# Embedding rows of six of the 1000-row tables fetched by one-hot matmul in place of indirect DMA, with features reordered and buffers aliased to save space

A Trainium2 kernel in raw Bass, reviewed for correctness before it was run.

## The reference

~~~python
import numpy as np
import jax
import jax.numpy as jnp
def _softmax(x, axis=-1):
    return jax.nn.softmax(x, axis=axis)
def _gelu(x):
    return jax.nn.gelu(x, approximate=True)
def _silu(x):
    return jax.nn.silu(x)
def _sigmoid(x):
    return jax.nn.sigmoid(x)
def _layernorm(x, axis=-1, eps=1e-05):
    m = jnp.mean(x, axis=axis, keepdims=True)
    v = jnp.var(x, axis=axis, keepdims=True)
    return (x - m) / jnp.sqrt(v + eps)
def _scatter_add(tgt, idx, src, axis=0):
    return tgt.at[idx].add(src)
def _segment_sum(src, seg, n):
    return jax.ops.segment_sum(src, seg, n)
kernel_name = 'mk_dlrm_tower_d1_rec_r8_0fd68d'
def setup_inputs(seed: int=0):
    np.random.seed(seed)
    _w = jnp.asarray
    def _rec_inputs():
        import jax
        import jax.numpy as jnp
        _tk = jax.random.key(seed)
        dense_ctx = jax.random.normal(jax.random.fold_in(_tk, 190), (512, 16), jnp.float32)
        ids = jnp.stack([jax.random.randint(jax.random.fold_in(_tk, 200 + f), (512,), 0, v, jnp.int32) for f, v in enumerate([1000, 1000, 1000, 12500, 125000, 12500, 12500, 1250, 12500, 12500, 12500, 12500, 12500, 12500, 125000, 1000, 1000, 12500, 1250, 12500, 1250, 12500, 12500, 1250, 12500, 1000, 1000, 1000, 1000, 1000, 12500, 12500])], axis=1)
        tbl_0 = 0.05 * jax.random.normal(jax.random.fold_in(_tk, 500 + 0), (1000, 64), jnp.float32)
        tbl_1 = 0.05 * jax.random.normal(jax.random.fold_in(_tk, 500 + 1), (1000, 64), jnp.float32)
        tbl_2 = 0.05 * jax.random.normal(jax.random.fold_in(_tk, 500 + 2), (1000, 64), jnp.float32)
        tbl_3 = 0.05 * jax.random.normal(jax.random.fold_in(_tk, 500 + 3), (12500, 64), jnp.float32)
        tbl_4 = 0.05 * jax.random.normal(jax.random.fold_in(_tk, 500 + 4), (125000, 64), jnp.float32)
        tbl_5 = 0.05 * jax.random.normal(jax.random.fold_in(_tk, 500 + 5), (12500, 64), jnp.float32)
        tbl_6 = 0.05 * jax.random.normal(jax.random.fold_in(_tk, 500 + 6), (12500, 64), jnp.float32)
        tbl_7 = 0.05 * jax.random.normal(jax.random.fold_in(_tk, 500 + 7), (1250, 64), jnp.float32)
        tbl_8 = 0.05 * jax.random.normal(jax.random.fold_in(_tk, 500 + 8), (12500, 64), jnp.float32)
        tbl_9 = 0.05 * jax.random.normal(jax.random.fold_in(_tk, 500 + 9), (12500, 64), jnp.float32)
        tbl_10 = 0.05 * jax.random.normal(jax.random.fold_in(_tk, 500 + 10), (12500, 64), jnp.float32)
        tbl_11 = 0.05 * jax.random.normal(jax.random.fold_in(_tk, 500 + 11), (12500, 64), jnp.float32)
        tbl_12 = 0.05 * jax.random.normal(jax.random.fold_in(_tk, 500 + 12), (12500, 64), jnp.float32)
        tbl_13 = 0.05 * jax.random.normal(jax.random.fold_in(_tk, 500 + 13), (12500, 64), jnp.float32)
        tbl_14 = 0.05 * jax.random.normal(jax.random.fold_in(_tk, 500 + 14), (125000, 64), jnp.float32)
        tbl_15 = 0.05 * jax.random.normal(jax.random.fold_in(_tk, 500 + 15), (1000, 64), jnp.float32)
        tbl_16 = 0.05 * jax.random.normal(jax.random.fold_in(_tk, 500 + 16), (1000, 64), jnp.float32)
        tbl_17 = 0.05 * jax.random.normal(jax.random.fold_in(_tk, 500 + 17), (12500, 64), jnp.float32)
        tbl_18 = 0.05 * jax.random.normal(jax.random.fold_in(_tk, 500 + 18), (1250, 64), jnp.float32)
        tbl_19 = 0.05 * jax.random.normal(jax.random.fold_in(_tk, 500 + 19), (12500, 64), jnp.float32)
        tbl_20 = 0.05 * jax.random.normal(jax.random.fold_in(_tk, 500 + 20), (1250, 64), jnp.float32)
        tbl_21 = 0.05 * jax.random.normal(jax.random.fold_in(_tk, 500 + 21), (12500, 64), jnp.float32)
        tbl_22 = 0.05 * jax.random.normal(jax.random.fold_in(_tk, 500 + 22), (12500, 64), jnp.float32)
        tbl_23 = 0.05 * jax.random.normal(jax.random.fold_in(_tk, 500 + 23), (1250, 64), jnp.float32)
        tbl_24 = 0.05 * jax.random.normal(jax.random.fold_in(_tk, 500 + 24), (12500, 64), jnp.float32)
        tbl_25 = 0.05 * jax.random.normal(jax.random.fold_in(_tk, 500 + 25), (1000, 64), jnp.float32)
        tbl_26 = 0.05 * jax.random.normal(jax.random.fold_in(_tk, 500 + 26), (1000, 64), jnp.float32)
        tbl_27 = 0.05 * jax.random.normal(jax.random.fold_in(_tk, 500 + 27), (1000, 64), jnp.float32)
        tbl_28 = 0.05 * jax.random.normal(jax.random.fold_in(_tk, 500 + 28), (1000, 64), jnp.float32)
        tbl_29 = 0.05 * jax.random.normal(jax.random.fold_in(_tk, 500 + 29), (1000, 64), jnp.float32)
        tbl_30 = 0.05 * jax.random.normal(jax.random.fold_in(_tk, 500 + 30), (12500, 64), jnp.float32)
        tbl_31 = 0.05 * jax.random.normal(jax.random.fold_in(_tk, 500 + 31), (12500, 64), jnp.float32)
        _rk = jax.random.fold_in(_tk, 7)
        W_top1 = 0.0441942 * jax.random.normal(jax.random.fold_in(_tk, 801), (512, 512), jnp.float32)
        W_top2 = 0.0441942 * jax.random.normal(jax.random.fold_in(_tk, 802), (512, 256), jnp.float32)
        W_top3 = 0.0625 * jax.random.normal(jax.random.fold_in(_tk, 803), (256, 1), jnp.float32)
        b_top1 = jnp.zeros((512,), jnp.float32)
        b_top2 = jnp.zeros((256,), jnp.float32)
        return (dense_ctx, ids, tbl_0, tbl_1, tbl_2, tbl_3, tbl_4, tbl_5, tbl_6, tbl_7, tbl_8, tbl_9, tbl_10, tbl_11, tbl_12, tbl_13, tbl_14, tbl_15, tbl_16, tbl_17, tbl_18, tbl_19, tbl_20, tbl_21, tbl_22, tbl_23, tbl_24, tbl_25, tbl_26, tbl_27, tbl_28, tbl_29, tbl_30, tbl_31, W_top1, b_top1, W_top2, b_top2, W_top3)
    dense_ctx, ids, tbl_0, tbl_1, tbl_2, tbl_3, tbl_4, tbl_5, tbl_6, tbl_7, tbl_8, tbl_9, tbl_10, tbl_11, tbl_12, tbl_13, tbl_14, tbl_15, tbl_16, tbl_17, tbl_18, tbl_19, tbl_20, tbl_21, tbl_22, tbl_23, tbl_24, tbl_25, tbl_26, tbl_27, tbl_28, tbl_29, tbl_30, tbl_31, W_top1, b_top1, W_top2, b_top2, W_top3 = _rec_inputs()
    def _L0_rec_setup():
        import jax, jax.numpy as jnp
        import numpy as np
        B, F, E = (512, 32, 64)
        P = F * (F - 1) // 2
        key = jax.random.key(seed)
        k1, k2 = jax.random.split(key)
        x = jax.random.normal(k1, (B, F, E), dtype=jnp.float32)
        kernel = jax.random.normal(k2, (E, P, E), dtype=jnp.float32) * 0.05
        return {'x': x, 'kernel': kernel}
    _L0_rec_all = _L0_rec_setup()
    _L0_rec_in = {k: v for k, v in _L0_rec_all.items() if k in ('kernel',)}
    del _L0_rec_all
    return {'dense_ctx': dense_ctx, 'ids': ids, 'tbl_0': tbl_0, 'tbl_1': tbl_1, 'tbl_2': tbl_2, 'tbl_3': tbl_3, 'tbl_4': tbl_4, 'tbl_5': tbl_5, 'tbl_6': tbl_6, 'tbl_7': tbl_7, 'tbl_8': tbl_8, 'tbl_9': tbl_9, 'tbl_10': tbl_10, 'tbl_11': tbl_11, 'tbl_12': tbl_12, 'tbl_13': tbl_13, 'tbl_14': tbl_14, 'tbl_15': tbl_15, 'tbl_16': tbl_16, 'tbl_17': tbl_17, 'tbl_18': tbl_18, 'tbl_19': tbl_19, 'tbl_20': tbl_20, 'tbl_21': tbl_21, 'tbl_22': tbl_22, 'tbl_23': tbl_23, 'tbl_24': tbl_24, 'tbl_25': tbl_25, 'tbl_26': tbl_26, 'tbl_27': tbl_27, 'tbl_28': tbl_28, 'tbl_29': tbl_29, 'tbl_30': tbl_30, 'tbl_31': tbl_31, 'W_top1': W_top1, 'b_top1': b_top1, 'W_top2': W_top2, 'b_top2': b_top2, 'W_top3': W_top3, 'L0_rec_kernel': _L0_rec_in['kernel']}
def reference(dense_ctx, ids, tbl_0, tbl_1, tbl_2, tbl_3, tbl_4, tbl_5, tbl_6, tbl_7, tbl_8, tbl_9, tbl_10, tbl_11, tbl_12, tbl_13, tbl_14, tbl_15, tbl_16, tbl_17, tbl_18, tbl_19, tbl_20, tbl_21, tbl_22, tbl_23, tbl_24, tbl_25, tbl_26, tbl_27, tbl_28, tbl_29, tbl_30, tbl_31, W_top1, b_top1, W_top2, b_top2, W_top3, L0_rec_kernel):
    import jax
    import jax.numpy as jnp
    def _L0_rec_ref(x, kernel):
        import jax, jax.numpy as jnp
        import numpy as np
        B, F, E = (512, 32, 64)
        P = F * (F - 1) // 2
        nf = x.shape[1]
        row_idx, col_idx = np.triu_indices(nf, k=1)
        p = x[:, row_idx, :]
        q = x[:, col_idx, :]
        kp = jnp.einsum('bpe,fpe,bpf->bp', p, kernel, q)
        return kp
    e = jnp.stack([tbl_0[ids[:, 0]], tbl_1[ids[:, 1]], tbl_2[ids[:, 2]], tbl_3[ids[:, 3]], tbl_4[ids[:, 4]], tbl_5[ids[:, 5]], tbl_6[ids[:, 6]], tbl_7[ids[:, 7]], tbl_8[ids[:, 8]], tbl_9[ids[:, 9]], tbl_10[ids[:, 10]], tbl_11[ids[:, 11]], tbl_12[ids[:, 12]], tbl_13[ids[:, 13]], tbl_14[ids[:, 14]], tbl_15[ids[:, 15]], tbl_16[ids[:, 16]], tbl_17[ids[:, 17]], tbl_18[ids[:, 18]], tbl_19[ids[:, 19]], tbl_20[ids[:, 20]], tbl_21[ids[:, 21]], tbl_22[ids[:, 22]], tbl_23[ids[:, 23]], tbl_24[ids[:, 24]], tbl_25[ids[:, 25]], tbl_26[ids[:, 26]], tbl_27[ids[:, 27]], tbl_28[ids[:, 28]], tbl_29[ids[:, 29]], tbl_30[ids[:, 30]], tbl_31[ids[:, 31]]], axis=1)
    z = _L0_rec_ref(e, L0_rec_kernel)
    z = z.reshape(z.shape[0], -1)
    h = jnp.concatenate([z, dense_ctx], axis=1)
    h = jnp.maximum(h @ W_top1 + b_top1, 0.0)
    h = jnp.maximum(h @ W_top2 + b_top2, 0.0)
    y = h @ W_top3
    return y
_drawn_inputs = setup_inputs
def setup_inputs(seed=0):
    import zlib
    import numpy as np
    out = dict(_drawn_inputs(seed))
    spreads = {'b_top1': (0.0, 0.1), 'b_top2': (0.0, 0.1)}
    factors = {'tbl_0': 6.746,
     'tbl_1': 5.893,
     'tbl_2': 5.925,
     'tbl_3': 5.853,
     'tbl_4': 5.194,
     'tbl_5': 6.216,
     'tbl_6': 5.859,
     'tbl_7': 5.251,
     'tbl_8': 5.98,
     'tbl_9': 5.444,
     'tbl_10': 5.938,
     'tbl_11': 5.458,
     'tbl_12': 5.264,
     'tbl_13': 5.552,
     'tbl_14': 5.982,
     'tbl_15': 5.631,
     'tbl_16': 5.246,
     'tbl_17': 6.087,
     'tbl_18': 5.357,
     'tbl_19': 5.809,
     'tbl_20': 5.676,
     'tbl_21': 5.964,
     'tbl_22': 6.061,
     'tbl_23': 6.043,
     'tbl_24': 6.093,
     'tbl_25': 5.235,
     'tbl_26': 6.184,
     'tbl_27': 5.743,
     'tbl_28': 6.133,
     'tbl_29': 5.895,
     'tbl_30': 6.028,
     'tbl_31': 6.563}
    for name, (base, spread) in spreads.items():
        noise = np.random.default_rng([zlib.crc32(name.encode()), seed]).standard_normal(out[name].shape)
        drawn = base * np.exp(spread * noise) if base else spread * noise
        out[name] = jnp.asarray(drawn.astype(out[name].dtype))
    for name, factor in factors.items():
        out[name] = (out[name] * factor).astype(out[name].dtype)
    return out
~~~

## The kernel before

This version passed the check below.

~~~python
import concourse.bass as bass
from concourse import mybir
from contextlib import ExitStack
F32 = mybir.dt.float32
F32R = mybir.dt.float32r
I32 = mybir.dt.int32
MULT = mybir.AluOpType.mult
ADD = mybir.AluOpType.add
SUB = mybir.AluOpType.subtract
NOT_EQUAL = mybir.AluOpType.not_equal
COPY = mybir.ActivationFunctionType.Copy
RELU = mybir.ActivationFunctionType.Relu
P = 128
FEATURES, EMB, BATCH = 32, 64, 512
BTILES = BATCH // P
COUPLES = FEATURES // 2
TILES = [(j, m) for j in range(1, FEATURES) for m in range((j + 1) // 2)]
NTILES = len(TILES)
ROUND = 4
ROUNDS = NTILES // ROUND
CHUNK = 16
CHUNKS = NTILES // CHUNK
CHUNK_ROUNDS = CHUNK // ROUND
BLOCK_ROUNDS = P // (2 * ROUND)
BLOCKS = ROUNDS // BLOCK_ROUNDS
STRIP = 32
PAIRS = FEATURES * (FEATURES - 1) // 2
DENSE = 16
H1, H2 = 512, 256
H1T, H2T = H1 // P, H2 // P
X_SLOTS = 3
M_SLOTS = 3
K_SLOTS = 3
PROD_SLOTS = 5
BIL_SLOTS = 3
def first_tile(couple):
    return couple * couple
def couple_round(couple):
    if couple == 0:
        return 0
    start, end = first_tile(couple - 1), first_tile(couple)
    return min(end // ROUND, max(-(-start // ROUND) + 1, (end - 12) // ROUND))
def chunk_round(q):
    return max(0, CHUNK_ROUNDS * q - 5)
def high_round(q):
    return max(0, chunk_round(q) - 3)
def z_row(tile, second):
    r = tile // ROUND
    return r // BLOCK_ROUNDS, STRIP * (tile % ROUND) + 2 * (r % BLOCK_ROUNDS) + second
def build(nc, ids, tables, kpairs, dense_rows, w1, b1, w2, b2, w3, out):
    couples_at, chunks_at, high_at = {}, {}, {}
    for k in range(COUPLES):
        couples_at.setdefault(couple_round(k), []).append(k)
    for q in range(CHUNKS):
        chunks_at.setdefault(chunk_round(q), []).append(q)
        high_at.setdefault(high_round(q), []).append(q)
    ctx = ExitStack()
    with ctx:
        def sb(name, shape, dt=F32):
            return ctx.enter_context(nc.sbuf_tensor(name, shape, dt))
        def sem(name):
            return ctx.enter_context(nc.semaphore(name))
        ids_sb = sb("ids_sb", [P, BTILES, FEATURES], I32)
        x_rows = sb("x_rows", [P, X_SLOTS, BTILES, 2 * EMB])
        ident = sb("ident", [P, P])
        x_t = sb("x_t", [P, COUPLES, BATCH])
        x_split = sb("x_split", [P, 2, 2, BATCH], F32R)
        moving = sb("moving", [P, M_SLOTS, 2, 2, BATCH], F32R)
        k_raw = sb("k_raw", [P, 2, CHUNK // 2 * P])
        k_split = sb("k_split", [P, 2, 2, CHUNK // 2 * P], F32R)
        k_st = sb("k_st", [P, K_SLOTS, CHUNK, P], F32R)
        prod = sb("prod", [P, PROD_SLOTS, 2, BATCH])
        pick = sb("pick", [P, 2 * STRIP - 2])
        z_t = sb("z_t", [P, BLOCKS, BATCH])
        dense_sb = sb("dense_sb", [P, BLOCKS, BATCH])
        w1_sb = sb("w1_sb", [P, BLOCKS, H1])
        b1_sb = sb("b1_sb", [P, H1T])
        w2_sb = sb("w2_sb", [P, H1T, H2])
        b2_sb = sb("b2_sb", [P, H2T])
        w3_sb = sb("w3_sb", [P, H2T])
        h1_t = sb("h1_t", [P, H1T, BATCH])
        h2_t = sb("h2_t", [P, H2T, BATCH])
        y_sb = sb("y_sb", [1, BATCH])
        bil = ctx.enter_context(nc.psum_tensor("bil", [P, BIL_SLOTS, 2, BATCH], F32))
        z_ps = ctx.enter_context(nc.psum_tensor("z_ps", [P, BATCH], F32))
        t_ps = ctx.enter_context(nc.psum_tensor("t_ps", [P, BATCH], F32))
        ids_in = sem("ids_in")
        weights_in = sem("weights_in")
        zeroed = sem("zeroed")
        pick_zeroed = sem("pick_zeroed")
        ident_ready = sem("ident_ready")
        pick_ready = sem("pick_ready")
        gathered = [sem(f"gathered{i}") for i in range(X_SLOTS)]
        transposed = sem("transposed")
        x_high = sem("x_high")
        x_ready = sem("x_ready")
        x_low = sem("x_low")
        moving_ready = sem("moving_ready")
        k_in = [sem(f"k_in{i}") for i in range(2)]
        k_high = sem("k_high")
        k_low = sem("k_low")
        k_placed = [sem(f"k_placed{i}") for i in range(K_SLOTS)]
        bil_done = sem("bil_done")
        prod_done = sem("prod_done")
        summed = sem("summed")
        z_copied = sem("z_copied")
        h1_sum = sem("h1_sum")
        h1_ready = sem("h1_ready")
        h2_sum = sem("h2_sum")
        h2_ready = sem("h2_ready")
        y_sum = sem("y_sum")
        y_ready = sem("y_ready")
        y_out = sem("y_out")
        block = ctx.enter_context(nc.Block())
        @block.gpsimd
        def _(pool):
            pool.wait_ge(zeroed, 1)
            nc.gpsimd.affine_select(out=ident[:, :], in_=ident[:, :], compare_op=NOT_EQUAL, fill=1.0,
                                    base=0, pattern=[[-1, P]], channel_multiplier=1).then_inc(ident_ready, 1)
            pool.wait_ge(ids_in, 16)
            for k in range(COUPLES):
                if k >= X_SLOTS:
                    pool.wait_ge(transposed, k - X_SLOTS + 1)
                for half in range(2):
                    for c in range(BTILES):
                        nc.gpsimd.indirect_dma_start(
                            x_rows[:, k % X_SLOTS, c, half * EMB:(half + 1) * EMB], None, tables[2 * k + half],
                            bass.IndirectOffsetOnAxis(ap=ids_sb[:, c, 2 * k + half:2 * k + half + 1], axis=0),
                        ).then_inc(gathered[k % X_SLOTS], 16)
        @block.sync
        def _(sp):
            sp.dma_start(ids_sb[:, :, :], ids).then_inc(ids_in, 16)
            for q in range(2):
                sp.dma_start(k_raw[:, q, :], kpairs[q, :, :]).then_inc(k_in[q], 16)
            for dst, src in ((dense_sb[:, :, :], dense_rows), (w1_sb[:, :, :], w1),
                             (b1_sb[:, :], b1), (w2_sb[:, :, :], w2), (b2_sb[:, :], b2), (w3_sb[:, :], w3)):
                sp.dma_start(dst, src).then_inc(weights_in, 16)
            half = CHUNK // 2
            for q in range(CHUNKS):
                sp.wait_ge(k_high, q + 1)
                sp.wait_ge(k_low, q + 1)
                if q + 2 < CHUNKS:
                    sp.dma_start(k_raw[:, q % 2, :], kpairs[q + 2, :, :]).then_inc(k_in[q % 2], 16)
                if q >= K_SLOTS:
                    sp.wait_ge(bil_done, (q - K_SLOTS + 1) * CHUNK // 2)
                for tiles in range(2):
                    for part in range(2):
                        sp.dma_start(
                            k_st[part * EMB:(part + 1) * EMB, q % K_SLOTS, tiles * half:(tiles + 1) * half, :].bitcast(F32),
                            k_split[tiles * EMB:(tiles + 1) * EMB, q % 2, part, :].bitcast(F32).rearrange(
                                "p (t n) -> p t n", t=half),
                        ).then_inc(k_placed[q % K_SLOTS], 16)
            sp.wait_ge(y_ready, 1)
            sp.dma_start(out, y_sb[:, :]).then_inc(y_out, 16)
            sp.wait_ge(y_out, 16)
        @block.scalar
        def _(act):
            def split_k(q):
                act.wait_ge(k_in[q % 2], 16 * (q // 2 + 1))
                if q >= 2:
                    act.wait_ge(k_placed[(q - 2) % K_SLOTS], 64 * ((q - 2) // K_SLOTS + 1))
                nc.scalar.activation(k_split[:, q % 2, 0, :], k_raw[:, q % 2, :], COPY).then_inc(k_high, 1)
            def prepare_x(k):
                act.wait_ge(transposed, k + 1)
                s = k % 2
                if k >= 2:
                    act.wait_ge(x_low, k - 1)
                nc.scalar.activation(x_split[:, s, 0, :], t_ps[:, :], COPY).then_inc(x_high, 1)
                if k >= M_SLOTS:
                    act.wait_ge(bil_done, (first_tile(k - M_SLOTS + 1) - 1) // 2 + 1)
                for feature in range(2):
                    rows = slice(feature * EMB, (feature + 1) * EMB)
                    for part in range(2):
                        if part == 0:
                            act.wait_ge(x_high, k + 1)
                        else:
                            act.wait_ge(x_low, k + 1)
                        for copy in range(2):
                            last = nc.scalar.activation(
                                moving[copy * EMB:(copy + 1) * EMB, k % M_SLOTS, feature, part, :],
                                x_split[rows, s, part, :].bitcast(F32), COPY)
                    last.then_inc(moving_ready, 1)
                    if feature == 0:
                        nc.scalar.activation(x_t[:, k, :], t_ps[:, :], COPY).then_inc(x_ready, 1)
            for r in range(ROUNDS):
                for q in high_at.get(r, []):
                    split_k(q)
                for k in couples_at.get(r, []):
                    prepare_x(k)
            act.wait_ge(weights_in, 16 * 6)
            for n in range(H1T):
                act.wait_ge(h1_sum, n + 1)
                nc.scalar.activation(h1_t[:, n, :], bil[:, n // 2, n % 2, :], RELU,
                                     bias=b1_sb[:, n:n + 1]).then_inc(h1_ready, 1)
            for n in range(H2T):
                act.wait_ge(h2_sum, n + 1)
                nc.scalar.activation(h2_t[:, n, :], bil[:, 2, n, :], RELU, bias=b2_sb[:, n:n + 1]).then_inc(h2_ready, 1)
            act.wait_ge(y_sum, 1)
            nc.scalar.activation(y_sb[:, :], t_ps[0:1, :], COPY).then_inc(y_ready, 1)
        @block.vector
        def _(dve):
            nc.vector.memset(ident[:, :], 0.0).then_inc(zeroed, 1)
            nc.vector.memset(pick[:, :], 0.0).then_inc(pick_zeroed, 1)
            dve.wait_ge(pick_zeroed, 1)
            nc.vector.memset(pick[0:EMB, STRIP - 2:STRIP - 1], 1.0)
            nc.vector.memset(pick[EMB:P, STRIP - 1:STRIP], 1.0).then_inc(pick_ready, 1)
            def split_k(q):
                dve.wait_ge(k_high, q + 1)
                nc.vector.tensor_tensor(k_split[:, q % 2, 1, :], k_raw[:, q % 2, :],
                                        k_split[:, q % 2, 0, :].bitcast(F32), SUB).then_inc(k_low, 1)
            def split_x(k):
                s = k % 2
                dve.wait_ge(x_high, k + 1)
                if k >= 2:
                    dve.wait_ge(moving_ready, 2 * (k - 1))
                nc.vector.tensor_tensor(x_split[:, s, 1, :], t_ps[:, :],
                                        x_split[:, s, 0, :].bitcast(F32), SUB).then_inc(x_low, 1)
            starts = {first_tile(m + 1) - 1 for m in range(COUPLES)}
            def multiply(g):
                dve.wait_ge(bil_done, g + 1)
                if g >= PROD_SLOTS:
                    dve.wait_ge(summed, (g - PROD_SLOTS) // 2 + 1)
                if 2 * g in starts or 2 * g + 1 in starts:
                    dve.wait_ge(x_ready, max(TILES[2 * g][1], TILES[2 * g + 1][1]) + 1)
                ma, mb = TILES[2 * g][1], TILES[2 * g + 1][1]
                if mb == ma + 1:
                    nc.vector.tensor_tensor(prod[:, g % PROD_SLOTS, :, :], bil[:, g % BIL_SLOTS, :, :],
                                            x_t[:, ma:ma + 2, :], MULT).then_inc(prod_done, 1)
                else:
                    nc.vector.tensor_tensor(prod[:, g % PROD_SLOTS, 0, :], bil[:, g % BIL_SLOTS, 0, :],
                                            x_t[:, ma, :], MULT)
                    nc.vector.tensor_tensor(prod[:, g % PROD_SLOTS, 1, :], bil[:, g % BIL_SLOTS, 1, :],
                                            x_t[:, mb, :], MULT).then_inc(prod_done, 1)
            def finish_block(g):
                dve.wait_ge(summed, BLOCK_ROUNDS * (g + 1))
                if g == 0:
                    dve.wait_ge(weights_in, 16 * 6)
                nc.vector.tensor_tensor(z_t[:, g, :], z_ps[:, :], dense_sb[:, g, :], ADD).then_inc(z_copied, 1)
            for r in range(ROUNDS):
                for q in chunks_at.get(r, []):
                    split_k(q)
                early = [k for k in couples_at.get(r, []) if first_tile(k) // ROUND <= r]
                for k in early:
                    split_x(k)
                multiply(2 * r)
                if r % BLOCK_ROUNDS == 1 and r > 1:
                    finish_block(r // BLOCK_ROUNDS - 1)
                for k in couples_at.get(r, []):
                    if k not in early:
                        split_x(k)
                multiply(2 * r + 1)
            finish_block(BLOCKS - 1)
        @block.tensor
        def _(pe):
            def transpose(k):
                slot = k % X_SLOTS
                pe.wait_ge(gathered[slot], 16 * 2 * BTILES * (k // X_SLOTS + 1))
                if k >= 1:
                    pe.wait_ge(x_ready, k)
                    pe.wait_ge(x_low, k)
                for c in range(BTILES):
                    last = nc.tensor.transpose(t_ps[:, c * P:(c + 1) * P], x_rows[:, slot, c, :], ident[:, :])
                last.then_inc(transposed, 1)
            def contract(g):
                if g >= BIL_SLOTS:
                    pe.wait_ge(prod_done, g - BIL_SLOTS + 1)
                for t in range(2):
                    tile = 2 * g + t
                    j = TILES[tile][0]
                    for part in range(2):
                        last = nc.tensor.matmul(
                            bil[:, g % BIL_SLOTS, t, :], k_st[:, tile // CHUNK % K_SLOTS, tile % CHUNK, :],
                            moving[:, j // 2 % M_SLOTS, j % 2, part, :], start=(part == 0), stop=(part == 1))
                last.then_inc(bil_done, 1)
            def sum_round(r):
                g, s = r // BLOCK_ROUNDS, r % BLOCK_ROUNDS
                pe.wait_ge(prod_done, 2 * r + 2)
                if s == 0 and g >= 1:
                    pe.wait_ge(z_copied, g)
                for c in range(ROUND):
                    last = nc.tensor.matmul(
                        z_ps[c * STRIP:(c + 1) * STRIP, :],
                        pick[:, STRIP - 2 - 2 * s:2 * STRIP - 2 - 2 * s],
                        prod[:, (2 * r + c // 2) % PROD_SLOTS, c % 2, :],
                        start=(s == 0), stop=(s == BLOCK_ROUNDS - 1), tile_position=(0, c * STRIP))
                last.then_inc(summed, 1)
            pe.wait_ge(ident_ready, 1)
            pe.wait_ge(pick_ready, 1)
            ready = 0
            for r in range(ROUNDS):
                for k in couples_at.get(r, []):
                    transpose(k)
                if r % CHUNK_ROUNDS == 0:
                    q = r // CHUNK_ROUNDS
                    pe.wait_ge(k_placed[q % K_SLOTS], 64 * (q // K_SLOTS + 1))
                for g in (2 * r, 2 * r + 1):
                    need = max(TILES[2 * g][0], TILES[2 * g + 1][0]) + 1
                    if need > ready:
                        pe.wait_ge(moving_ready, need)
                        ready = need
                    contract(g)
                if r >= 1:
                    sum_round(r - 1)
            sum_round(ROUNDS - 1)
            pe.wait_ge(weights_in, 16 * 6)
            pe.wait_ge(z_copied, BLOCKS - 1)
            for n in range(H1T):
                cols = slice(n * P, (n + 1) * P)
                for g in range(BLOCKS - 1):
                    nc.tensor.matmul(bil[:, n // 2, n % 2, :], w1_sb[:, g, cols], z_t[:, g, :],
                                     start=(g == 0), stop=False)
            pe.wait_ge(z_copied, BLOCKS)
            for n in range(H1T):
                nc.tensor.matmul(bil[:, n // 2, n % 2, :], w1_sb[:, BLOCKS - 1, n * P:(n + 1) * P],
                                 z_t[:, BLOCKS - 1, :], start=False, stop=True).then_inc(h1_sum, 1)
            for n in range(H1T):
                pe.wait_ge(h1_ready, n + 1)
                for m in range(H2T):
                    last = nc.tensor.matmul(bil[:, 2, m, :], w2_sb[:, n, m * P:(m + 1) * P], h1_t[:, n, :],
                                            start=(n == 0), stop=(n == H1T - 1))
                    if n == H1T - 1:
                        last.then_inc(h2_sum, 1)
            for m in range(H2T):
                pe.wait_ge(h2_ready, m + 1)
                last = nc.tensor.matmul(t_ps[0:1, :], w3_sb[:, m:m + 1], h2_t[:, m, :],
                                        start=(m == 0), stop=(m == H2T - 1))
            last.then_inc(y_sum, 1)
def kernel(**inputs):
    import numpy as np
    import concourse.bacc as bacc
    from concourse.bass_utils import run_bass_kernel_spmd
    first, second = np.triu_indices(FEATURES, k=1)
    pair_of = {(int(i), int(j)): n for n, (i, j) in enumerate(zip(first, second))}
    order = [pair_of.get((2 * m + h, j), PAIRS) for j, m in TILES for h in range(2)]
    weight = np.asarray(inputs["L0_rec_kernel"])
    padded = np.concatenate([weight, np.zeros((EMB, 1, EMB), weight.dtype)], axis=1)[:, order, :]
    kpairs = padded.reshape(EMB, CHUNKS, 2, CHUNK // 2 * P).transpose(1, 2, 0, 3).reshape(
        CHUNKS, P, CHUNK // 2 * P)
    w1 = np.asarray(inputs["W_top1"])
    row_of = np.full((BLOCKS, P), PAIRS)
    for t, (j, m) in enumerate(TILES):
        for h in range(2):
            row_of[z_row(t, h)] = pair_of.get((2 * m + h, j), PAIRS)
    dense_of = np.full((BLOCKS, P), DENSE)
    paddings = [z_row(t, 1) for t, (j, m) in enumerate(TILES) if 2 * m + 1 == j]
    for d, at in enumerate(paddings):
        row_of[at], dense_of[at] = PAIRS + d, d
    w1_rows = w1[row_of]
    dense = np.asarray(inputs["dense_ctx"]).T
    dense_rows = np.concatenate([dense, np.zeros((1, BATCH), dense.dtype)], axis=0)[dense_of]
    ids = np.asarray(inputs["ids"]).reshape(BTILES, P, FEATURES).transpose(1, 0, 2)
    arrays = {
        "ids": ids,
        **{f"tbl_{n}": np.asarray(inputs[f"tbl_{n}"]) for n in range(FEATURES)},
        "kpairs": kpairs,
        "dense_rows": dense_rows.transpose(1, 0, 2),
        "w1": w1_rows.transpose(1, 0, 2),
        "b1": np.asarray(inputs["b_top1"]).reshape(H1T, P).T,
        "w2": np.asarray(inputs["W_top2"]).reshape(H1T, P, H2).transpose(1, 0, 2),
        "b2": np.asarray(inputs["b_top2"]).reshape(H2T, P).T,
        "w3": np.asarray(inputs["W_top3"]).reshape(H2T, P).T,
    }
    nc = bacc.Bacc("TRN2", target_bir_lowering=False, num_devices=1)
    aps = {}
    for name in list(arrays):
        array = np.ascontiguousarray(arrays.pop(name))
        arrays[name + "_dram"] = array
        aps[name] = nc.dram_tensor(name + "_dram", array.shape, mybir.dt.from_np(array.dtype),
                                   kind="ExternalInput").ap()
    out = nc.dram_tensor("out_dram", (BATCH, 1), F32, kind="ExternalOutput").ap()
    build(nc, aps["ids"], [aps[f"tbl_{n}"] for n in range(FEATURES)], aps["kpairs"], aps["dense_rows"], aps["w1"], aps["b1"], aps["w2"], aps["b2"], aps["w3"], out.rearrange("b o -> o b"))
    result = run_bass_kernel_spmd(nc, [arrays], core_ids=[0])
    return result.results[0]["out_dram"]
~~~

## The change

The 32 features are reordered so that six of the 1000-row tables form the first three couples. Their rows come from TensorE instead of the GpSimd indirect gathers. Each table is loaded as 125 partitions by 8 chunks and split into a high and a low float32r part. VectorE compares the broadcast ids with row numbers to make one-hot operands, and eight accumulating matmuls per feature put both parts, already transposed, into `t_ps`. The pair kernels and `W_top1` rows are permuted on the host to match, and `z_t` and `prod` double as staging to save SBUF space.

~~~diff
--- before.py
+++ after.py
@@ -6,15 +6,26 @@
 I32 = mybir.dt.int32
 MULT = mybir.AluOpType.mult
 ADD = mybir.AluOpType.add
 SUB = mybir.AluOpType.subtract
+IS_EQUAL = mybir.AluOpType.is_equal
 NOT_EQUAL = mybir.AluOpType.not_equal
 COPY = mybir.ActivationFunctionType.Copy
 RELU = mybir.ActivationFunctionType.Relu
 P = 128
 FEATURES, EMB, BATCH = 32, 64, 512
 BTILES = BATCH // P
 COUPLES = FEATURES // 2
+TABLE_ROWS = (1000, 1000, 1000, 12500, 125000, 12500, 12500, 1250, 12500, 12500, 12500, 12500, 12500, 12500,
+              125000, 1000, 1000, 12500, 1250, 12500, 1250, 12500, 12500, 1250, 12500, 1000, 1000, 1000, 1000,
+              1000, 12500, 12500)
+HOT = 6
+HOT_ROWS = 1000
+HOT_CHUNKS = 8
+HOT_PARTS = HOT_ROWS // HOT_CHUNKS
+HOT_COUPLES = HOT // 2
+ORDER = [n for n in range(FEATURES) if TABLE_ROWS[n] == HOT_ROWS][:HOT]
+ORDER += [n for n in range(FEATURES) if n not in ORDER]
 TILES = [(j, m) for j in range(1, FEATURES) for m in range((j + 1) // 2)]
 NTILES = len(TILES)
 ROUND = 4
 ROUNDS = NTILES // ROUND
@@ -29,10 +40,11 @@
 H1, H2 = 512, 256
 H1T, H2T = H1 // P, H2 // P
 X_SLOTS = 3
 M_SLOTS = 3
+HOT_SLOTS = 4
 K_SLOTS = 3
-PROD_SLOTS = 5
+PROD_SLOTS = 4
 BIL_SLOTS = 3
 def first_tile(couple):
     return couple * couple
 def couple_round(couple):
@@ -46,9 +58,9 @@
     return max(0, chunk_round(q) - 3)
 def z_row(tile, second):
     r = tile // ROUND
     return r // BLOCK_ROUNDS, STRIP * (tile % ROUND) + 2 * (r % BLOCK_ROUNDS) + second
-def build(nc, ids, tables, kpairs, dense_rows, w1, b1, w2, b2, w3, out):
+def build(nc, ids, ids_hot, tables, kpairs, dense_rows, w1, b1, w2, b2, w3, out):
     couples_at, chunks_at, high_at = {}, {}, {}
     for k in range(COUPLES):
         couples_at.setdefault(couple_round(k), []).append(k)
     for q in range(CHUNKS):
@@ -61,8 +73,11 @@
         def sem(name):
             return ctx.enter_context(nc.semaphore(name))
         ids_sb = sb("ids_sb", [P, BTILES, FEATURES], I32)
         x_rows = sb("x_rows", [P, X_SLOTS, BTILES, 2 * EMB])
+        hot_row = sb("hot_row", [P, HOT_CHUNKS])
+        hot_table = sb("hot_table", [P, 2, HOT_CHUNKS, 2, EMB], F32R)
+        one_hot = sb("one_hot", [P, HOT_SLOTS, BATCH], F32R)
         ident = sb("ident", [P, P])
         x_t = sb("x_t", [P, COUPLES, BATCH])
         x_split = sb("x_split", [P, 2, 2, BATCH], F32R)
         moving = sb("moving", [P, M_SLOTS, 2, 2, BATCH], F32R)
@@ -77,11 +92,13 @@
         b1_sb = sb("b1_sb", [P, H1T])
         w2_sb = sb("w2_sb", [P, H1T, H2])
         b2_sb = sb("b2_sb", [P, H2T])
         w3_sb = sb("w3_sb", [P, H2T])
-        h1_t = sb("h1_t", [P, H1T, BATCH])
-        h2_t = sb("h2_t", [P, H2T, BATCH])
         y_sb = sb("y_sb", [1, BATCH])
+        hot_ids = z_t[:, 0:2, :].bitcast(I32)
+        hot_raw = z_t[:, 2:4, :].rearrange("p s (c e) -> p s c e", e=EMB)
+        h2_t = prod[:, 0, :, :]
+        h1_t = prod[:, 1:3, :, :].rearrange("p a b n -> p (a b) n")
         bil = ctx.enter_context(nc.psum_tensor("bil", [P, BIL_SLOTS, 2, BATCH], F32))
         z_ps = ctx.enter_context(nc.psum_tensor("z_ps", [P, BATCH], F32))
         t_ps = ctx.enter_context(nc.psum_tensor("t_ps", [P, BATCH], F32))
         ids_in = sem("ids_in")
@@ -90,8 +107,16 @@
         pick_zeroed = sem("pick_zeroed")
         ident_ready = sem("ident_ready")
         pick_ready = sem("pick_ready")
         gathered = [sem(f"gathered{i}") for i in range(X_SLOTS)]
+        rows_numbered = sem("rows_numbered")
+        hot_in = [sem(f"hot_in{i}") for i in range(2)]
+        hot_high = sem("hot_high")
+        hot_low = sem("hot_low")
+        hot_made = sem("hot_made")
+        hot_used = sem("hot_used")
+        hot_moved = sem("hot_moved")
+        hot_added = sem("hot_added")
         transposed = sem("transposed")
         x_high = sem("x_high")
         x_ready = sem("x_ready")
         x_low = sem("x_low")
@@ -116,28 +141,43 @@
         def _(pool):
             pool.wait_ge(zeroed, 1)
             nc.gpsimd.affine_select(out=ident[:, :], in_=ident[:, :], compare_op=NOT_EQUAL, fill=1.0,
                                     base=0, pattern=[[-1, P]], channel_multiplier=1).then_inc(ident_ready, 1)
+            nc.gpsimd.iota(hot_row[0:HOT_PARTS, :], pattern=[[1, HOT_CHUNKS]], base=0,
+                           channel_multiplier=HOT_CHUNKS,
+                           allow_small_or_imprecise_dtypes=True).then_inc(rows_numbered, 1)
             pool.wait_ge(ids_in, 16)
-            for k in range(COUPLES):
-                if k >= X_SLOTS:
-                    pool.wait_ge(transposed, k - X_SLOTS + 1)
+            for k in range(HOT_COUPLES, COUPLES):
+                n = k - HOT_COUPLES
+                if n >= X_SLOTS:
+                    pool.wait_ge(transposed, n - X_SLOTS + 1)
                 for half in range(2):
                     for c in range(BTILES):
                         nc.gpsimd.indirect_dma_start(
-                            x_rows[:, k % X_SLOTS, c, half * EMB:(half + 1) * EMB], None, tables[2 * k + half],
+                            x_rows[:, n % X_SLOTS, c, half * EMB:(half + 1) * EMB], None, tables[2 * k + half],
                             bass.IndirectOffsetOnAxis(ap=ids_sb[:, c, 2 * k + half:2 * k + half + 1], axis=0),
-                        ).then_inc(gathered[k % X_SLOTS], 16)
+                        ).then_inc(gathered[n % X_SLOTS], 16)
         @block.sync
         def _(sp):
             sp.dma_start(ids_sb[:, :, :], ids).then_inc(ids_in, 16)
-            for q in range(2):
-                sp.dma_start(k_raw[:, q, :], kpairs[q, :, :]).then_inc(k_in[q], 16)
+            def load_hot(f):
+                sp.dma_start(hot_ids[0:HOT_PARTS, f % 2, :],
+                             ids_hot[f:f + 1, :].broadcast_to([HOT_PARTS, BATCH])).then_inc(hot_in[f % 2], 16)
+                sp.dma_start(hot_raw[0:HOT_PARTS, f % 2, :, :],
+                             tables[f].rearrange("(p c) e -> p c e", c=HOT_CHUNKS)).then_inc(hot_in[f % 2], 16)
+            load_hot(0)
+            sp.dma_start(k_raw[:, 0, :], kpairs[0, :, :]).then_inc(k_in[0], 16)
+            load_hot(1)
+            sp.dma_start(k_raw[:, 1, :], kpairs[1, :, :]).then_inc(k_in[1], 16)
             for dst, src in ((dense_sb[:, :, :], dense_rows), (w1_sb[:, :, :], w1),
                              (b1_sb[:, :], b1), (w2_sb[:, :, :], w2), (b2_sb[:, :], b2), (w3_sb[:, :], w3)):
                 sp.dma_start(dst, src).then_inc(weights_in, 16)
             half = CHUNK // 2
             for q in range(CHUNKS):
+                for f in range(2 * q + 2, min(2 * q + 4, HOT)):
+                    sp.wait_ge(hot_low, f - 1)
+                    sp.wait_ge(hot_made, HOT_CHUNKS * (f - 1))
+                    load_hot(f)
                 sp.wait_ge(k_high, q + 1)
                 sp.wait_ge(k_low, q + 1)
                 if q + 2 < CHUNKS:
                     sp.dma_start(k_raw[:, q % 2, :], kpairs[q + 2, :, :]).then_inc(k_in[q % 2], 16)
@@ -159,35 +199,61 @@
                 act.wait_ge(k_in[q % 2], 16 * (q // 2 + 1))
                 if q >= 2:
                     act.wait_ge(k_placed[(q - 2) % K_SLOTS], 64 * ((q - 2) // K_SLOTS + 1))
                 nc.scalar.activation(k_split[:, q % 2, 0, :], k_raw[:, q % 2, :], COPY).then_inc(k_high, 1)
-            def prepare_x(k):
-                act.wait_ge(transposed, k + 1)
-                s = k % 2
-                if k >= 2:
-                    act.wait_ge(x_low, k - 1)
-                nc.scalar.activation(x_split[:, s, 0, :], t_ps[:, :], COPY).then_inc(x_high, 1)
+            def split_table(f):
+                act.wait_ge(hot_in[f % 2], 32 * (f // 2 + 1))
+                if f >= 2:
+                    act.wait_ge(hot_used, HOT_CHUNKS * (f - 1))
+                nc.scalar.activation(hot_table[0:HOT_PARTS, f % 2, :, 0, :], hot_raw[0:HOT_PARTS, f % 2, :, :],
+                                     COPY).then_inc(hot_high, 1)
+            def wait_for_slot(k):
                 if k >= M_SLOTS:
                     act.wait_ge(bil_done, (first_tile(k - M_SLOTS + 1) - 1) // 2 + 1)
+            def prepare_hot(f):
+                act.wait_ge(hot_used, HOT_CHUNKS * (f + 1))
+                wait_for_slot(f // 2)
+                for part in range(2):
+                    for copy in range(2):
+                        last = nc.scalar.activation(
+                            moving[copy * EMB:(copy + 1) * EMB, f // 2 % M_SLOTS, f % 2, part, :],
+                            t_ps[part * EMB:(part + 1) * EMB, :], COPY)
+                    last.then_inc(hot_moved if part == 0 else moving_ready, 1)
+            def prepare_x(k):
+                n = k - HOT_COUPLES
+                act.wait_ge(transposed, n + 1)
+                s = n % 2
+                if n >= 2:
+                    act.wait_ge(x_low, n - 1)
+                nc.scalar.activation(x_split[:, s, 0, :], t_ps[:, :], COPY).then_inc(x_high, 1)
+                wait_for_slot(k)
                 for feature in range(2):
                     rows = slice(feature * EMB, (feature + 1) * EMB)
                     for part in range(2):
                         if part == 0:
-                            act.wait_ge(x_high, k + 1)
+                            act.wait_ge(x_high, n + 1)
                         else:
-                            act.wait_ge(x_low, k + 1)
+                            act.wait_ge(x_low, n + 1)
                         for copy in range(2):
                             last = nc.scalar.activation(
                                 moving[copy * EMB:(copy + 1) * EMB, k % M_SLOTS, feature, part, :],
                                 x_split[rows, s, part, :].bitcast(F32), COPY)
                     last.then_inc(moving_ready, 1)
                     if feature == 0:
                         nc.scalar.activation(x_t[:, k, :], t_ps[:, :], COPY).then_inc(x_ready, 1)
+            split_table(0)
+            split_table(1)
             for r in range(ROUNDS):
                 for q in high_at.get(r, []):
                     split_k(q)
                 for k in couples_at.get(r, []):
-                    prepare_x(k)
+                    if k >= HOT_COUPLES:
+                        prepare_x(k)
+                        continue
+                    for f in (2 * k, 2 * k + 1):
+                        if f + 2 < HOT:
+                            split_table(f + 2)
+                        prepare_hot(f)
             act.wait_ge(weights_in, 16 * 6)
             for n in range(H1T):
                 act.wait_ge(h1_sum, n + 1)
                 nc.scalar.activation(h1_t[:, n, :], bil[:, n // 2, n % 2, :], RELU,
@@ -207,22 +273,45 @@
             def split_k(q):
                 dve.wait_ge(k_high, q + 1)
                 nc.vector.tensor_tensor(k_split[:, q % 2, 1, :], k_raw[:, q % 2, :],
                                         k_split[:, q % 2, 0, :].bitcast(F32), SUB).then_inc(k_low, 1)
+            def make_hot(f):
+                dve.wait_ge(hot_high, f + 1)
+                nc.vector.tensor_tensor(hot_table[0:HOT_PARTS, f % 2, :, 1, :], hot_raw[0:HOT_PARTS, f % 2, :, :],
+                                        hot_table[0:HOT_PARTS, f % 2, :, 0, :].bitcast(F32), SUB).then_inc(hot_low, 1)
+                if f == 0:
+                    dve.wait_ge(rows_numbered, 1)
+                for c in range(HOT_CHUNKS):
+                    made = f * HOT_CHUNKS + c
+                    if made >= HOT_SLOTS:
+                        dve.wait_ge(hot_used, made - HOT_SLOTS + 1)
+                    nc.vector.tensor_scalar(one_hot[0:HOT_PARTS, made % HOT_SLOTS, :], hot_ids[0:HOT_PARTS, f % 2, :],
+                                            hot_row[0:HOT_PARTS, c:c + 1], None, IS_EQUAL).then_inc(hot_made, 1)
+            def add_hot(f):
+                rows = slice(f % 2 * EMB, f % 2 * EMB + EMB)
+                dve.wait_ge(hot_moved, f + 1)
+                nc.vector.tensor_tensor(x_t[rows, f // 2, :], t_ps[EMB:P, :],
+                                        moving[EMB:P, f // 2 % M_SLOTS, f % 2, 0, :].bitcast(F32),
+                                        ADD).then_inc(hot_added, 1)
             def split_x(k):
-                s = k % 2
-                dve.wait_ge(x_high, k + 1)
-                if k >= 2:
-                    dve.wait_ge(moving_ready, 2 * (k - 1))
+                n = k - HOT_COUPLES
+                s = n % 2
+                dve.wait_ge(x_high, n + 1)
+                if n >= 2:
+                    dve.wait_ge(moving_ready, HOT + 2 * (n - 1))
                 nc.vector.tensor_tensor(x_split[:, s, 1, :], t_ps[:, :],
                                         x_split[:, s, 0, :].bitcast(F32), SUB).then_inc(x_low, 1)
             starts = {first_tile(m + 1) - 1 for m in range(COUPLES)}
             def multiply(g):
                 dve.wait_ge(bil_done, g + 1)
                 if g >= PROD_SLOTS:
                     dve.wait_ge(summed, (g - PROD_SLOTS) // 2 + 1)
                 if 2 * g in starts or 2 * g + 1 in starts:
-                    dve.wait_ge(x_ready, max(TILES[2 * g][1], TILES[2 * g + 1][1]) + 1)
+                    m = max(TILES[2 * g][1], TILES[2 * g + 1][1])
+                    if m < HOT_COUPLES:
+                        dve.wait_ge(hot_added, 2 * m + 2)
+                    else:
+                        dve.wait_ge(x_ready, m - HOT_COUPLES + 1)
                 ma, mb = TILES[2 * g][1], TILES[2 * g + 1][1]
                 if mb == ma + 1:
                     nc.vector.tensor_tensor(prod[:, g % PROD_SLOTS, :, :], bil[:, g % BIL_SLOTS, :, :],
                                             x_t[:, ma:ma + 2, :], MULT).then_inc(prod_done, 1)
@@ -240,25 +329,49 @@
                 for q in chunks_at.get(r, []):
                     split_k(q)
                 early = [k for k in couples_at.get(r, []) if first_tile(k) // ROUND <= r]
                 for k in early:
-                    split_x(k)
+                    if k >= HOT_COUPLES:
+                        split_x(k)
+                hot = [f for k in couples_at.get(r, []) if k < HOT_COUPLES for f in (2 * k, 2 * k + 1)]
+                for n, f in enumerate(hot):
+                    make_hot(f)
+                    if n:
+                        add_hot(f - 1)
+                if hot:
+                    add_hot(hot[-1])
                 multiply(2 * r)
                 if r % BLOCK_ROUNDS == 1 and r > 1:
                     finish_block(r // BLOCK_ROUNDS - 1)
                 for k in couples_at.get(r, []):
-                    if k not in early:
+                    if k not in early and k >= HOT_COUPLES:
                         split_x(k)
                 multiply(2 * r + 1)
             finish_block(BLOCKS - 1)
         @block.tensor
         def _(pe):
+            def look_up(f):
+                pe.wait_ge(hot_low, f + 1)
+                if f >= 1:
+                    pe.wait_ge(moving_ready, f)
+                    pe.wait_ge(hot_added, f)
+                for c in range(HOT_CHUNKS):
+                    made = f * HOT_CHUNKS + c
+                    pe.wait_ge(hot_made, made + 1)
+                    nc.tensor.matmul(
+                        t_ps[:, :], hot_table[0:HOT_PARTS, f % 2, c, :, :].rearrange("p a e -> p (a e)"),
+                        one_hot[0:HOT_PARTS, made % HOT_SLOTS, :], start=(c == 0), stop=(c == HOT_CHUNKS - 1),
+                    ).then_inc(hot_used, 1)
             def transpose(k):
-                slot = k % X_SLOTS
-                pe.wait_ge(gathered[slot], 16 * 2 * BTILES * (k // X_SLOTS + 1))
-                if k >= 1:
-                    pe.wait_ge(x_ready, k)
-                    pe.wait_ge(x_low, k)
+                n = k - HOT_COUPLES
+                slot = n % X_SLOTS
+                pe.wait_ge(gathered[slot], 16 * 2 * BTILES * (n // X_SLOTS + 1))
+                if n == 0:
+                    pe.wait_ge(moving_ready, HOT)
+                    pe.wait_ge(hot_added, HOT)
+                else:
+                    pe.wait_ge(x_ready, n)
+                    pe.wait_ge(x_low, n)
                 for c in range(BTILES):
                     last = nc.tensor.transpose(t_ps[:, c * P:(c + 1) * P], x_rows[:, slot, c, :], ident[:, :])
                 last.then_inc(transposed, 1)
             def contract(g):
@@ -288,9 +401,13 @@
             pe.wait_ge(pick_ready, 1)
             ready = 0
             for r in range(ROUNDS):
                 for k in couples_at.get(r, []):
-                    transpose(k)
+                    if k < HOT_COUPLES:
+                        look_up(2 * k)
+                        look_up(2 * k + 1)
+                    else:
+                        transpose(k)
                 if r % CHUNK_ROUNDS == 0:
                     q = r // CHUNK_ROUNDS
                     pe.wait_ge(k_placed[q % K_SLOTS], 64 * (q // K_SLOTS + 1))
                 for g in (2 * r, 2 * r + 1):
@@ -329,29 +446,37 @@
     import numpy as np
     import concourse.bacc as bacc
     from concourse.bass_utils import run_bass_kernel_spmd
     first, second = np.triu_indices(FEATURES, k=1)
-    pair_of = {(int(i), int(j)): n for n, (i, j) in enumerate(zip(first, second))}
-    order = [pair_of.get((2 * m + h, j), PAIRS) for j, m in TILES for h in range(2)]
+    number = {(int(i), int(j)): n for n, (i, j) in enumerate(zip(first, second))}
+    def pair(tile, h):
+        j, m = TILES[tile]
+        if 2 * m + h == j:
+            return PAIRS, False
+        a, b = ORDER[2 * m + h], ORDER[j]
+        return number[min(a, b), max(a, b)], b < a
     weight = np.asarray(inputs["L0_rec_kernel"])
-    padded = np.concatenate([weight, np.zeros((EMB, 1, EMB), weight.dtype)], axis=1)[:, order, :]
+    both = np.concatenate([weight.transpose(1, 0, 2), weight.transpose(1, 2, 0), np.zeros((1, EMB, EMB), weight.dtype)])
+    pairs = [pair(t, h) for t in range(NTILES) for h in range(2)]
+    padded = both[[2 * PAIRS if n == PAIRS else n + PAIRS * turned for n, turned in pairs]].transpose(1, 0, 2)
     kpairs = padded.reshape(EMB, CHUNKS, 2, CHUNK // 2 * P).transpose(1, 2, 0, 3).reshape(
         CHUNKS, P, CHUNK // 2 * P)
     w1 = np.asarray(inputs["W_top1"])
     row_of = np.full((BLOCKS, P), PAIRS)
-    for t, (j, m) in enumerate(TILES):
+    for t in range(NTILES):
         for h in range(2):
-            row_of[z_row(t, h)] = pair_of.get((2 * m + h, j), PAIRS)
+            row_of[z_row(t, h)] = pair(t, h)[0]
     dense_of = np.full((BLOCKS, P), DENSE)
     paddings = [z_row(t, 1) for t, (j, m) in enumerate(TILES) if 2 * m + 1 == j]
     for d, at in enumerate(paddings):
         row_of[at], dense_of[at] = PAIRS + d, d
     w1_rows = w1[row_of]
     dense = np.asarray(inputs["dense_ctx"]).T
     dense_rows = np.concatenate([dense, np.zeros((1, BATCH), dense.dtype)], axis=0)[dense_of]
-    ids = np.asarray(inputs["ids"]).reshape(BTILES, P, FEATURES).transpose(1, 0, 2)
+    ids = np.asarray(inputs["ids"])[:, ORDER]
     arrays = {
-        "ids": ids,
+        "ids": ids.reshape(BTILES, P, FEATURES).transpose(1, 0, 2),
+        "ids_hot": ids[:, :HOT].T,
         **{f"tbl_{n}": np.asarray(inputs[f"tbl_{n}"]) for n in range(FEATURES)},
         "kpairs": kpairs,
         "dense_rows": dense_rows.transpose(1, 0, 2),
         "w1": w1_rows.transpose(1, 0, 2),
@@ -367,7 +492,7 @@
         arrays[name + "_dram"] = array
         aps[name] = nc.dram_tensor(name + "_dram", array.shape, mybir.dt.from_np(array.dtype),
                                    kind="ExternalInput").ap()
     out = nc.dram_tensor("out_dram", (BATCH, 1), F32, kind="ExternalOutput").ap()
-    build(nc, aps["ids"], [aps[f"tbl_{n}"] for n in range(FEATURES)], aps["kpairs"], aps["dense_rows"], aps["w1"], aps["b1"], aps["w2"], aps["b2"], aps["w3"], out.rearrange("b o -> o b"))
+    build(nc, aps["ids"], aps["ids_hot"], [aps[f"tbl_{n}"] for n in ORDER], aps["kpairs"], aps["dense_rows"], aps["w1"], aps["b1"], aps["w2"], aps["b2"], aps["w3"], out.rearrange("b o -> o b"))
     result = run_bass_kernel_spmd(nc, [arrays], core_ids=[0])
     return result.results[0]["out_dram"]
~~~

## The check

The check is the build for the chip, then a run in the instruction-level simulator with its race detector on. The run must end, and the outputs must be finite and agree with the reference within bounds. The ways it can end:

A. it passes
B. a data race: two accesses to the same memory (SBUF, PSUM or DRAM) that nothing orders, a PSUM bank conflict among them
C. a semaphore race: a wait that different increments can meet, or an increment or clear that is not ordered with a wait and can change what the wait sees
D. deadlock or hang: instructions wait on each other for ever, whether the build finds the cycle, the simulator stops, or the run times out
E. NaN or inf turns up in an output or on the way
F. wrong values: finite, but they differ from the reference by more than the check allows
G. a read of memory that was never written or still holds another tile's data, or an access out of bounds
H. the build refuses the kernel: no space, an operand or instruction that the hardware rules do not allow, or a check of the builder such as low-precision accumulation
I. the chip stops the program with an error

## The review, before the run

**Least trusted place: the hot pipeline's waits in round 0**

`couple_round` gives 0 for couples 0 and 1, and 1 for couple 2. In round 0 VectorE therefore has `hot = [0, 1, 2, 3]`. The loop `make_hot(f); if n: add_hot(f - 1)` gives the program order make_hot(0), make_hot(1), add_hot(0), and so on.

make_hot(0) is sound. For made = 4..7 it waits for `hot_used` 1..4. look_up(0) supplies these after `hot_low` 1 and each `hot_made`. PE ends with `hot_used` = 8.

make_hot(1) has made = 8..15 and waits for `hot_used >= made - HOT_SLOTS + 1`. For made = 8..11 that is 5..8, which is met. For made = 12 it is 9.

The ninth increment is the first matmul of look_up(1). Before it stand `pe.wait_ge(moving_ready, f)` and `pe.wait_ge(hot_added, f)` with f = 1. `hot_added` is raised only by add_hot(0), which VectorE reaches after make_hot(1). VectorE waits for PE at 9 and PE waits for VectorE at 1. Running one feature ahead needs eight one-hot slots, and `HOT_SLOTS = 4`.

A second cycle closes without that one:
- `high_at[0]` is [0, 1, 2], so ScalarE runs split_k(2) before prepare_hot(0).
- split_k(2) waits for `k_in[0] >= 32`, the load of chunk 2.
- SP issues that load in trip q = 0, after the new loop over f = 2, 3. For f = 3 that loop waits for `hot_made >= 16`.
- `hot_made` 16 needs `hot_used` 12, hence four matmuls of look_up(1).
- look_up(1) needs `moving_ready >= 1` from prepare_hot(0), which is behind split_k(2).

At the stop, `hot_made` is 12, `hot_used` 8, `hot_added` 0 and `moving_ready` 0. This is the Trainium skill's "Debugging Trainium Hangs" case of unsatisfiable semaphore waits.

**Could something fail earlier?**

- Space: about 186 KB per partition, close to the old total. `h1_t` and `h2_t` move into `prod`, which loses a slot.
- Shapes: 1000 = 125 × 8. `hot_raw` is [125, 8, 64], and the lhsT is [125, 128] after the rearrange. All six tables have 1000 rows (0, 1, 2, 15, 16, 25).
- Row numbers: iota gives 8p + c, matching `(p c) e`. Ids below 1000 are exact in fp32.
- `hot_in`: two DMAs per slot, 32 per trip. load_hot(2) follows `hot_low` 1 and `hot_made` 8, so raw data and ids have been read.
- `one_hot` reuse: `hot_used` orders matmul made−4 before the rewrite.
- `hot_table`: low waits for `hot_high`, and PE waits for `hot_low`. The matmuls read only the 125 written partitions.
- The int32 `tensor_scalar` with an fp32 scalar and a float32r output is the likeliest thing for a builder to refuse. It looks legal.

**Places the run does not reach**

- `hot_moved` is raised after part 0. add_hot then reads `t_ps[EMB:P]` on VectorE while ScalarE copies the same bank and quadrants for part 1. The Trainium skill's "PSUM — Partial Sum Buffer" counts read against read as a collision. add_hot(0) never issues, so this stays hidden.
- `z_t` aliases: the hot staging ends long before finish_block(0) in round 17. Safe.
- `prod` aliases: `h1_t` and `h2_t` are written after the last sum_round. Safe.
- `PROD_SLOTS = 4`: multiply(2r) needs `summed` r−1, which PE issues in round r−1. No cycle.
- Gathers and transposes rebased by n = k − 3: counts agree. split_x's `HOT + 2 * (n - 1)` matches six hot increments plus two per couple.
- Host permutation: a turned pair uses the transposed kernel, and `row_of` uses the same pair. The values look right.

**Chances:** A 2%, B 4%, C 1%, D 87%, E 1%, F 1%, G 1%, H 3%, I 0%.

Forecast: D

## The result

The version deadlocked.

~~~text
DeadlockException: Deadlock detected!
simulate(): machine quiescent with 17 timeline(s) still parked — deadlock:
  core 0 I-132: parked on SemWait { wait: SyncWait { sync_type: semaphore, id: 118, ant_name: Some("transposed"), wait_mode: sem_ge_imm, wait_value: Some(1), wait_reg: None }, receive_overhead_ns: 8 }
  core 0 I-1495: parked on SemWait { wait: SyncWait { sync_type: semaphore, id: 122, ant_name: Some("moving_ready"), wait_mode: sem_ge_imm, wait_value: Some(1), wait_reg: None }, receive_overhead_ns: 12 }
  core 0 I-401: parked on SemWait { wait: SyncWait { sync_type: semaphore, id: 114, ant_name: Some("hot_made"), wait_mode: sem_ge_imm, wait_value: Some(16), wait_reg: None }, receive_overhead_ns: 0 }
  core 0 I-548: parked on SemWait { wait: SyncWait { sync_type: semaphore, id: 123, ant_name: Some("k_in0"), wait_mode: sem_ge_imm, wait_value: Some(32), wait_reg: None }, receive_overhead_ns: 4 }
  core 0 I-902: parked on SemWait { wait: SyncWait { sync_type: semaphore, id: 115, ant_name: Some("hot_used"), wait_mode: sem_ge_imm, wait_value: Some(9), wait_reg: None }, receive_overhead_ns: 7 }
  core 0 I-904: parked on DeviceAcquire { device: Engine { engine: DVE, component: WAIT_STAGE }, role: OTHER, parts: DeviceParts { mask: 65535, mode: 0 } }
  core 0 I-906: parked on DeviceAcquire { device: Engine { engine: DVE, component: WAIT_STAGE }, role: OTHER, parts: DeviceParts { mask: 65535, mode: 0 } }
  core 0 I-908: parked on DeviceAcquire { device: Engine { engine: DVE, component: WAIT_STAGE }, role: OTHER, parts: DeviceParts { mask: 65535, mode: 0 } }
  core 0 I-910: parked on DeviceAcquire { device: Engine { engine: DVE, component: WAIT_STAGE }, role: OTHER, parts: DeviceParts { mask: 65535, mode: 0 } }
  core 0 I-912: parked on DeviceAcquire { device: Engine { engine: DVE, component: WAIT_STAGE }, role: OTHER, parts: DeviceParts { mask: 65535, mode: 0 } }
  core 0 I-914: parked on DeviceAcquire { device: Engine { engine: DVE, component: WAIT_STAGE }, role: OTHER, parts: DeviceParts { mask: 65535, mode: 0 } }
  core 0 I-916: parked on DeviceAcquire { device: Engine { engine: DVE, component: WAIT_STAGE }, role: OTHER, parts: DeviceParts { mask: 65535, mode: 0 } }
  core 0 I-918: parked on DeviceAcquire { device: Engine { engine: DVE, component: WAIT_STAGE }, role: OTHER, parts: DeviceParts { mask: 65535, mode: 0 } }
  core 0 I-926: parked on DeviceAcquire { device: Engine { engine: DVE, component: ISSUE_QUEUE }, role: OTHER, parts: DeviceParts { mask: 65535, mode: 0 } }
  Core 0: AC
~~~

## The repair

A later version passed the same check. Against the failing version:

~~~diff
--- before.py
+++ after.py
@@ -55,7 +55,7 @@
 def chunk_round(q):
     return max(0, CHUNK_ROUNDS * q - 5)
 def high_round(q):
-    return max(0, chunk_round(q) - 3)
+    return max(q > 1, chunk_round(q) - 3)
 def z_row(tile, second):
     r = tile // ROUND
     return r // BLOCK_ROUNDS, STRIP * (tile % ROUND) + 2 * (r % BLOCK_ROUNDS) + second
@@ -114,7 +114,6 @@
         hot_low = sem("hot_low")
         hot_made = sem("hot_made")
         hot_used = sem("hot_used")
-        hot_moved = sem("hot_moved")
         hot_added = sem("hot_added")
         transposed = sem("transposed")
         x_high = sem("x_high")
@@ -209,6 +208,8 @@
             def wait_for_slot(k):
                 if k >= M_SLOTS:
                     act.wait_ge(bil_done, (first_tile(k - M_SLOTS + 1) - 1) // 2 + 1)
+                    if k - M_SLOTS < HOT_COUPLES:
+                        act.wait_ge(hot_added, 2 * (k - M_SLOTS + 1))
             def prepare_hot(f):
                 act.wait_ge(hot_used, HOT_CHUNKS * (f + 1))
                 wait_for_slot(f // 2)
@@ -217,7 +218,7 @@
                         last = nc.scalar.activation(
                             moving[copy * EMB:(copy + 1) * EMB, f // 2 % M_SLOTS, f % 2, part, :],
                             t_ps[part * EMB:(part + 1) * EMB, :], COPY)
-                    last.then_inc(hot_moved if part == 0 else moving_ready, 1)
+                last.then_inc(moving_ready, 1)
             def prepare_x(k):
                 n = k - HOT_COUPLES
                 act.wait_ge(transposed, n + 1)
@@ -274,13 +275,15 @@
                 dve.wait_ge(k_high, q + 1)
                 nc.vector.tensor_tensor(k_split[:, q % 2, 1, :], k_raw[:, q % 2, :],
                                         k_split[:, q % 2, 0, :].bitcast(F32), SUB).then_inc(k_low, 1)
-            def make_hot(f):
+            def make_hot(f, add):
                 dve.wait_ge(hot_high, f + 1)
                 nc.vector.tensor_tensor(hot_table[0:HOT_PARTS, f % 2, :, 1, :], hot_raw[0:HOT_PARTS, f % 2, :, :],
                                         hot_table[0:HOT_PARTS, f % 2, :, 0, :].bitcast(F32), SUB).then_inc(hot_low, 1)
                 if f == 0:
                     dve.wait_ge(rows_numbered, 1)
                 for c in range(HOT_CHUNKS):
+                    if c == HOT_SLOTS and add:
+                        add_hot(f - 1)
                     made = f * HOT_CHUNKS + c
                     if made >= HOT_SLOTS:
                         dve.wait_ge(hot_used, made - HOT_SLOTS + 1)
@@ -288,9 +291,9 @@
                                             hot_row[0:HOT_PARTS, c:c + 1], None, IS_EQUAL).then_inc(hot_made, 1)
             def add_hot(f):
                 rows = slice(f % 2 * EMB, f % 2 * EMB + EMB)
-                dve.wait_ge(hot_moved, f + 1)
-                nc.vector.tensor_tensor(x_t[rows, f // 2, :], t_ps[EMB:P, :],
-                                        moving[EMB:P, f // 2 % M_SLOTS, f % 2, 0, :].bitcast(F32),
+                dve.wait_ge(moving_ready, f + 1)
+                nc.vector.tensor_tensor(x_t[rows, f // 2, :], moving[EMB:P, f // 2 % M_SLOTS, f % 2, 0, :].bitcast(F32),
+                                        moving[EMB:P, f // 2 % M_SLOTS, f % 2, 1, :].bitcast(F32),
                                         ADD).then_inc(hot_added, 1)
             def split_x(k):
                 n = k - HOT_COUPLES
@@ -334,9 +337,7 @@
                         split_x(k)
                 hot = [f for k in couples_at.get(r, []) if k < HOT_COUPLES for f in (2 * k, 2 * k + 1)]
                 for n, f in enumerate(hot):
-                    make_hot(f)
-                    if n:
-                        add_hot(f - 1)
+                    make_hot(f, n > 0)
                 if hot:
                     add_hot(hot[-1])
                 multiply(2 * r)
@@ -353,7 +354,6 @@
                 pe.wait_ge(hot_low, f + 1)
                 if f >= 1:
                     pe.wait_ge(moving_ready, f)
-                    pe.wait_ge(hot_added, f)
                 for c in range(HOT_CHUNKS):
                     made = f * HOT_CHUNKS + c
                     pe.wait_ge(hot_made, made + 1)
@@ -367,7 +367,6 @@
                 pe.wait_ge(gathered[slot], 16 * 2 * BTILES * (n // X_SLOTS + 1))
                 if n == 0:
                     pe.wait_ge(moving_ready, HOT)
-                    pe.wait_ge(hot_added, HOT)
                 else:
                     pe.wait_ge(x_ready, n)
                     pe.wait_ge(x_low, n)
~~~

## Which parts matter

Each of these was run through the same check:

- only the part of the repair at lines 58 to 58 (from `return max(0, chunk_round(q) - 3)`) of the failing version: deadlocked, as before
- only the part of the repair at lines 356 to 370 (from `pe.wait_ge(hot_added, f)`) of the failing version: deadlocked, as before
- the repair without its part at lines 58 to 58 (from `return max(0, chunk_round(q) - 3)`) of the failing version: deadlocked, as before
- the repair without its part at lines 117 to 212 (from `hot_moved = sem("hot_moved")`) of the failing version: passed the check
- the repair without its part at lines 284 to 284 (from `made = f * HOT_CHUNKS + c`) of the failing version: deadlocked, as before
- the repair without its part at lines 356 to 370 (from `pe.wait_ge(hot_added, f)`) of the failing version: passed the check

## Why

Two wait cycles close in round 0, and each is enough to hang the kernel.

**First cycle, VectorE and TensorE.** `couple_round` gives 0 for couples 0 and 1, so VectorE has `hot = [0, 1, 2, 3]`. The failing code runs `make_hot(f)` and then `add_hot(f - 1)`, so add_hot(0) follows all of make_hot(1). With `HOT_SLOTS = 4`, chunk c = 4 of make_hot(1) has made = 12 and waits for `hot_used` 9.

The ninth increment is the first matmul of look_up(1). In code order that matmul stands behind `pe.wait_ge(moving_ready, f)` and `pe.wait_ge(hot_added, f)` with f = 1. `hot_added` 1 comes only from add_hot(0), which stands after VectorE's wait.

**Second cycle, four engines.**
- `high_round(2)` is 0, so ScalarE runs split_k(2) ahead of prepare_hot(0). It waits for `k_in[0]` 32.
- SP issues that load in trip q = 0, after the loop over f = 2, 3. At f = 3 it waits for `hot_made` 16.
- VectorE is held at `hot_made` 12 by `hot_used` 9.
- TensorE is held in look_up(1) by `moving_ready` 1, which prepare_hot(0) would raise behind split_k(2).

The message shows exactly these waits: `k_in0` 32, `hot_made` 16, `hot_used` 9, `moving_ready` 1. GpSimd's wait for `transposed` 1 is a bystander, and the `DeviceAcquire` entries are later VectorE instructions queued behind the stuck one. TensorE stops at the `moving_ready` wait, so the message does not print the `hot_added` wait behind it.

**What removes it.** `return max(q > 1, chunk_round(q) - 3)` moves split_k(2) to round 1, after prepare_hot(0) to (3). That opens the second cycle. Alone it still deadlocked, as the first cycle predicts, and the repair without it deadlocked too.

The first cycle is opened on VectorE by `if c == HOT_SLOTS and add:`. add_hot(f − 1) now runs after four one-hots, before the wait for `hot_used` 9. The repair without the part that drops TensorE's `hot_added` waits passed, so that part is not needed. Alone it deadlocked; by reading, ScalarE is still stuck in split_k(2). Dropping those waits together with the `high_round` line but with the old add_hot order was not run. By reading it would also open the first cycle, but with add_hot still reading `t_ps` nothing would keep the next look_up from overwriting what add_hot reads.

The run without the part at line 284 deadlocked, but it says little about placement. If only the inserted call was left out, add_hot(0), (1), (2) and (4) vanish. `hot_added` then reaches 1 in round 0, and `multiply(0)` waits for 2. Its message is not shown.

**Not part of the deadlock.** The repair without the part at lines 117 to 212, with the `hot_moved` deletion and the `hot_added` guard in `wait_for_slot`, passed. By reading, other waits already order that slot reuse.

add_hot now takes both operands from `moving`; before, its low part came from `t_ps`. This frees TensorE to overwrite `t_ps` without waiting for add_hot, and ends VectorE's read of a bank that ScalarE may be reading. No run isolates it, so whether the old form would have been reported is open.

The repair is a cure: it reorders work so that every wait has a reachable producer.

## On a chip

The same harm would come on a chip. Each engine runs its own in-order stream and the counts can never be reached, so the run would hang and time out; the Trainium skill's page "Debugging Trainium Hangs" names unsatisfiable semaphore waits first among the usual causes of a kernel hang. No chip run is shown.

## The review in hindsight

The review was right, and it named both cycles. The deciding step was counting the ring: "For made = 12 it is 9", followed by asking who raises the ninth `hot_used` and finding add_hot(0) after make_hot(1) in VectorE's order. The second step was evaluating `high_at[0]` as [0, 1, 2] and following split_k(2) through SP's new loop.

Its predicted stop, with `hot_made` 12, `hot_used` 8 and `moving_ready` 0, agrees with the parked waits for 16, 9 and 1. Its statement that the second cycle closes without the first agrees with the run in which TensorE's `hot_added` waits were dropped alone and the kernel still deadlocked. The run of the `high_round` line alone shows that the first cycle closes without the second.

The concern about ScalarE and VectorE both reading `t_ps` in add_hot is neither confirmed nor refuted, because the failing version never got there and no run isolates the change.

## What to carry to other kernels

When a producer runs one item ahead through a ring, count the slots it needs before the consumer's next step. Here eight chunks went through four slots, while the consumer waited for a step placed after all eight.

When new waits go into an in-order queue such as SP's, list everything already issued behind them and ask whether the new waits depend on it. Here the chunk 2 load stood behind a wait for one-hots that needed ScalarE to get past that same load.

After one cycle is found, look for another: here opening either cycle alone left the kernel hung.
